# Starting credit on the semaphores of the per-group loop, with every wait on them offset to match

A Trainium2 kernel in raw Bass, reviewed for correctness before it was run.

## The reference

~~~python
import numpy as np
import jax
import jax.numpy as jnp
def _softmax(x, axis=-1):
    return jax.nn.softmax(x, axis=axis)
def _gelu(x):
    return jax.nn.gelu(x, approximate=True)
def _silu(x):
    return jax.nn.silu(x)
def _sigmoid(x):
    return jax.nn.sigmoid(x)
def _layernorm(x, axis=-1, eps=1e-05):
    m = jnp.mean(x, axis=axis, keepdims=True)
    v = jnp.var(x, axis=axis, keepdims=True)
    return (x - m) / jnp.sqrt(v + eps)
def _scatter_add(tgt, idx, src, axis=0):
    return tgt.at[idx].add(src)
def _segment_sum(src, seg, n):
    return jax.ops.segment_sum(src, seg, n)
kernel_name = 'mk_prb_d1_jaxref_r8_002e7b'
def setup_inputs(seed: int=0):
    np.random.seed(seed)
    _w = jnp.asarray
    def _L0_attn_setup():
        import jax, jax.numpy as jnp
        import numpy as np
        D_MODEL = 512
        N_Q = 32
        N_KV = 8
        HD = 128
        SLIDE = 64
        def _gqa_swa_attention(q, k, v, slide):
            B, Hq, N, D = q.shape
            Hkv = k.shape[1]
            G = Hq // Hkv
            qg = q.reshape(B, Hkv, G, N, D)
            scale = 1.0 / jnp.sqrt(jnp.asarray(D, q.dtype))
            s = jnp.einsum('bhgnd,bhmd->bhgnm', qg, k) * scale
            i = jnp.arange(N)[:, None]
            j = jnp.arange(N)[None, :]
            mask = j <= i
            if slide > 0:
                mask = mask & (i - j < slide)
            s = jnp.where(mask[None, None, None], s, jnp.asarray(-jnp.inf, s.dtype))
            p = jax.nn.softmax(s, axis=-1)
            o = jnp.einsum('bhgnm,bhmd->bhgnd', p, v)
            return o.reshape(B, Hq, N, D)
        key = jax.random.key(seed)
        ks = jax.random.split(key, 5)
        std = 0.01
        x = jax.random.normal(ks[0], (2, 256, D_MODEL), dtype=jnp.float32)
        wq = jax.random.normal(ks[1], (N_Q * HD, D_MODEL), dtype=jnp.float32) * std
        wk = jax.random.normal(ks[2], (N_KV * HD, D_MODEL), dtype=jnp.float32) * std
        wv = jax.random.normal(ks[3], (N_KV * HD, D_MODEL), dtype=jnp.float32) * std
        wo = jax.random.normal(ks[4], (D_MODEL, N_Q * HD), dtype=jnp.float32) * std
        return {'x': x, 'wq': wq, 'wk': wk, 'wv': wv, 'wo': wo}
    _L0_attn_in = _L0_attn_setup()
    def _L0_ffn_setup():
        import jax, jax.numpy as jnp
        import numpy as np
        TOP_K = 2
        key = jax.random.key(seed)
        k0, k1, k2 = jax.random.split(key, 3)
        B, S, D, H, E = (4, 256, 512, 512, 8)
        sc = 1.0 / np.sqrt(D).astype(np.float32)
        x = jax.random.normal(k0, (B, S, D), dtype=jnp.float32)
        W_gate = jax.random.normal(k1, (D, E), dtype=jnp.float32) * sc
        b_gate = jnp.zeros((E,), dtype=jnp.float32)
        W_e = jax.random.normal(k2, (E, D, H), dtype=jnp.float32) * sc
        b_e = jnp.zeros((E, H), dtype=jnp.float32)
        return {'x': x, 'W_gate': W_gate, 'b_gate': b_gate, 'W_e': W_e, 'b_e': b_e}
    _L0_ffn_in = _L0_ffn_setup()
    _d = {'L0_attn_x': _L0_attn_in['x'], 'L0_attn_wq': _L0_attn_in['wq'], 'L0_attn_wk': _L0_attn_in['wk'], 'L0_attn_wv': _L0_attn_in['wv'], 'L0_attn_wo': _L0_attn_in['wo'], 'L0_ffn_W_gate': _L0_ffn_in['W_gate'], 'L0_ffn_b_gate': _L0_ffn_in['b_gate'], 'L0_ffn_W_e': _L0_ffn_in['W_e'], 'L0_ffn_b_e': _L0_ffn_in['b_e']}
    _x0 = _d['L0_attn_x']
    _d['L0_attn_x'] = jax.random.normal(jax.random.fold_in(jax.random.key(seed), 1), (2, 512, 512), dtype=_x0.dtype)
    del _x0
    return _d
def reference(L0_attn_x, L0_attn_wq, L0_attn_wk, L0_attn_wv, L0_attn_wo, L0_ffn_W_gate, L0_ffn_b_gate, L0_ffn_W_e, L0_ffn_b_e):
    def _L0_attn_ref(x, wq, wk, wv, wo):
        import jax, jax.numpy as jnp
        import numpy as np
        D_MODEL = 512
        N_Q = 32
        N_KV = 8
        HD = 128
        SLIDE = 64
        def _gqa_swa_attention(q, k, v, slide):
            B, Hq, N, D = q.shape
            Hkv = k.shape[1]
            G = Hq // Hkv
            qg = q.reshape(B, Hkv, G, N, D)
            scale = 1.0 / jnp.sqrt(jnp.asarray(D, q.dtype))
            s = jnp.einsum('bhgnd,bhmd->bhgnm', qg, k) * scale
            i = jnp.arange(N)[:, None]
            j = jnp.arange(N)[None, :]
            mask = j <= i
            if slide > 0:
                mask = mask & (i - j < slide)
            s = jnp.where(mask[None, None, None], s, jnp.asarray(-jnp.inf, s.dtype))
            p = jax.nn.softmax(s, axis=-1)
            o = jnp.einsum('bhgnm,bhmd->bhgnd', p, v)
            return o.reshape(B, Hq, N, D)
        B, N, _ = x.shape
        q = (x @ wq.T).reshape(B, N, N_Q, HD).transpose(0, 2, 1, 3)
        k = (x @ wk.T).reshape(B, N, N_KV, HD).transpose(0, 2, 1, 3)
        v = (x @ wv.T).reshape(B, N, N_KV, HD).transpose(0, 2, 1, 3)
        o = _gqa_swa_attention(q, k, v, SLIDE)
        o = o.transpose(0, 2, 1, 3).reshape(B, N, N_Q * HD)
        return o @ wo.T
    def _L0_ffn_ref(x, W_gate, b_gate, W_e, b_e):
        import jax, jax.numpy as jnp
        import numpy as np
        TOP_K = 2
        logits = x @ W_gate + b_gate
        _, top_idx = jax.lax.top_k(logits, TOP_K)
        y_all = jax.nn.relu(jnp.einsum('bsd,edh->bseh', x, W_e) + b_e)
        y = jnp.take_along_axis(y_all, top_idx[..., None], axis=2)
        return y.mean(axis=2)
    x = L0_attn_x
    xn = _layernorm(x, axis=-1)
    x = x + _L0_attn_ref(xn, L0_attn_wq, L0_attn_wk, L0_attn_wv, L0_attn_wo) + _L0_ffn_ref(xn, L0_ffn_W_gate, L0_ffn_b_gate, L0_ffn_W_e, L0_ffn_b_e)
    return x
_drawn_inputs = setup_inputs
def setup_inputs(seed=0):
    import zlib
    import numpy as np
    out = dict(_drawn_inputs(seed))
    spreads = {'L0_ffn_b_gate': (0.0, 0.1), 'L0_ffn_b_e': (0.0, 0.1)}
    factors = {'L0_attn_wq': 8.0, 'L0_attn_wk': 8.0, 'L0_attn_wv': 3.003, 'L0_attn_wo': 2.969}
    for name, (base, spread) in spreads.items():
        noise = np.random.default_rng([zlib.crc32(name.encode()), seed]).standard_normal(out[name].shape)
        drawn = base * np.exp(spread * noise) if base else spread * noise
        out[name] = jnp.asarray(drawn.astype(out[name].dtype))
    for name, factor in factors.items():
        out[name] = (out[name] * factor).astype(out[name].dtype)
    return out
~~~

## The kernel before

This version passed the check below.

~~~python
import concourse.bass as bass
from concourse import mybir
from contextlib import ExitStack
P = 128
NB, NTOK, DM = 2, 512, 512
T = NB * NTOK // P
TB = NTOK // P
KC = DM // P
HD = 128
HG = 4
G = 8
W = 64
NJ = NTOK // W
KCOLS = W + NTOK
NEG = -3.0e38
EPS = 1e-5
ITEMS = 16
CHUNKS = 7
SLOT = [0, 1, 2, 0, 1, 2, 1]
def build(nc, x, wq, wk, wv, wo, wg, bg, we, be, out):
    fp32 = mybir.dt.float32
    f32r = mybir.dt.float32r
    u32 = mybir.dt.uint32
    ALU = mybir.AluOpType
    ACT = mybir.ActivationFunctionType
    AX = mybir.AxisListType
    SCALE = float(HD) ** -0.5
    ctx = ExitStack()
    with ctx:
        def sb(name, shape, dt=fp32):
            return ctx.enter_context(nc.sbuf_tensor(name, shape, dt))
        def pair(name, shape):
            return sb(name + "_hi", shape, f32r), sb(name + "_lo", shape, f32r)
        def sem(name):
            return ctx.enter_context(nc.semaphore(name))
        xT = pair("xT", [P, KC, T * P])
        w_kv = pair("w_kv", [P, 2, KC, P])
        w_q = pair("w_q", [P, HG, KC, P])
        w_e = pair("w_e", [P, KC, DM])
        w_o = pair("w_o", [P, HG, DM])
        stage = sb("stage", [P, 3, 1024])
        kT = pair("kT", [P, NB, KCOLS])
        vT = sb("vT", [P, NB, KCOLS])
        v = pair("v", [P, NB * NJ, HD])
        qT = pair("qT", [P, NJ, HG, W])
        sm = sb("sm", [P, 2, 4, P])
        pr = sb("pr", [P, 2, 4, P])
        pT = pair("pT", [P, 2, HG, W])
        oT = pair("oT", [P, HG, P])
        acc = sb("acc", [P, T, DM])
        y = sb("y", [P, DM])
        be_b = sb("be_b", [P, DM])
        ident = sb("ident", [P, P])
        mask = sb("mask", [P, 2, P])
        wg_f = sb("wg_f", [P, KC, G])
        wg_s = pair("wg_s", [P, KC, G])
        bg_b = sb("bg_b", [P, G])
        iota_e = sb("iota_e", [P, G])
        stats = sb("stats", [P, T, 6])
        mv = sb("mv", [P, T, 2])
        ve = sb("ve", [P, T])
        sd = sb("sd", [P, T])
        rs = sb("rs", [P, T])
        tmp = sb("tmp", [P, T])
        lg = sb("lg", [P, T, G])
        top = sb("top", [P, T, 8])
        topi = sb("topi", [P, T, 8], u32)
        topf = sb("topf", [P, T, 2])
        eq = sb("eq", [P, T, 2, G])
        gate = sb("gate", [P, G, T])
        gate_g = sb("gate_g", [P, T])
        nmax = sb("nmax", [P, 2, 4])
        rsum = sb("rsum", [P, 2, 4])
        rinv = sb("rinv", [P, 4])
        carry = sb("carry", [P, 1])
        def bank(name):
            return ctx.enter_context(nc.psum_tensor(name, [P, 512], fp32))
        p_item = [bank("p_item0"), bank("p_item1")]
        p_s = [bank("p_s0"), bank("p_s1")]
        p_pt, p_o, p_out, p_y = bank("p_pt"), bank("p_o"), bank("p_out"), bank("p_y")
        x_in = [sem(f"x_in{i}") for i in range(T)]
        small_in = sem("small_in")
        w_in = [sem(f"w_in{i}") for i in range(3)]
        be_in = sem("be_in")
        w_split = sem("w_split")
        consts = sem("consts")
        wg_hi_done, wg_done = sem("wg_hi_done"), sem("wg_done")
        pool_chain = sem("pool_chain")
        split_hi = sem("split_hi")
        ln_var, ln_sd, ln_xn = sem("ln_var"), sem("ln_sd"), sem("ln_xn")
        ln_t, ln_hi, ln_lo, ln_lg = sem("ln_t"), sem("ln_hi"), sem("ln_lo"), sem("ln_lg")
        lg_read = sem("lg_read")
        dve_chain = sem("dve_chain")
        item_mm = sem("item_mm")
        item_hi = sem("item_hi")
        item_out = sem("item_out")
        s_mm, s_read, s_max = sem("s_mm"), sem("s_read"), sem("s_max")
        p_exp, p_inv, p_norm = sem("p_exp"), sem("p_inv"), sem("p_norm")
        pt_mm, pt_hi, pt_lo = sem("pt_mm"), sem("pt_hi"), sem("pt_lo")
        o_mm, o_hi, o_lo = sem("o_mm"), sem("o_hi"), sem("o_lo")
        out_mm, out_acc = sem("out_mm"), sem("out_acc")
        y_mm, y_bias, y_relu, y_acc = sem("y_mm"), sem("y_bias"), sem("y_relu"), sem("y_acc")
        gate_done = sem("gate_done")
        stored = sem("stored")
        ITEM = [("k", 0), ("k", 1), ("v", 0), ("v", 1)]
        for i in range(HG):
            ITEM += [("q", i), ("t", i)]
        ITEM += [("q", HG + i) for i in range(HG)]
        HI_COUNT = [sum(k != "v" for k, _ in ITEM[:i + 1]) for i in range(ITEMS)]
        Q1 = ITEMS - HG
        F = lambda a: a.bitcast(fp32)
        block = ctx.enter_context(nc.Block())
        @block.sync
        def _(sp):
            for t in range(T):
                sp.dma_start(acc[:, t, :], x[t * P:(t + 1) * P, :]).then_inc(x_in[t], 16)
            sp.dma_start(wg_f[:, :, :], wg.rearrange("(k p) e -> p k e", p=P)).then_inc(small_in, 16)
            sp.dma_start(bg_b[:, :], bg.partition_broadcast(P)).then_inc(small_in, 16)
            with sp.Fori(0, G) as g:
                src = [(stage[:, 0, 0:512], wk[g, :, :]), (stage[:, 0, 512:1024], wv[g, :, :]),
                       (stage[:, 1, :], wq[g, :, 0:1024]), (stage[:, 2, :], wq[g, :, 1024:2048])]
                sp.wait_ge(w_split, g * CHUNKS)
                for dst, s in src[:2]:
                    sp.dma_start(dst, s).then_inc(w_in[0], 16)
                for slot, (dst, s) in enumerate(src[2:]):
                    sp.dma_start(dst, s).then_inc(w_in[1 + slot], 16)
                sp.wait_ge(y_bias, g * T)
                sp.dma_start(be_b[:, :], be[g, :].partition_broadcast(P)).then_inc(be_in, 16)
                late = [we[g, :, 0:1024], we[g, :, 1024:2048], wo[g, :, 0:1024], wo[g, :, 1024:2048]]
                for c, s in zip(range(3, CHUNKS), late):
                    prev = max(i for i in range(c) if SLOT[i] == SLOT[c])
                    sp.wait_ge(w_split, g * CHUNKS + prev + 1)
                    sp.dma_start(stage[:, SLOT[c], :], s).then_inc(w_in[SLOT[c]], 16)
            for t in range(T):
                sp.wait_ge(out_acc, (G - 1) * T + t + 1)
                sp.dma_start(out[t * P:(t + 1) * P, :], acc[:, t, :]).then_inc(stored, 16)
            sp.wait_ge(stored, 16 * T)
        @block.gpsimd
        def _(pool):
            chain = [0]
            def link(ins):
                chain[0] += 1
                ins.then_inc(pool_chain, 1)
                pool.wait_ge(pool_chain, chain[0])
            link(nc.gpsimd.memset(ident[:, :], 0.0))
            link(nc.gpsimd.affine_select(out=ident[:, :], in_=ident[:, :], compare_op=ALU.not_equal, fill=1.0,
                                         base=0, pattern=[[-1, P]], channel_multiplier=1))
            link(nc.gpsimd.memset(mask[:, :, :], 0.0))
            for half in range(2):
                m = mask[half * W:(half + 1) * W, :, :]
                link(nc.gpsimd.affine_select(out=m, in_=m, compare_op=ALU.is_gt, fill=NEG, base=0,
                                             pattern=[[0, 2], [1, P]], channel_multiplier=-1))
                link(nc.gpsimd.affine_select(out=m, in_=m, compare_op=ALU.is_ge, fill=NEG, base=W,
                                             pattern=[[0, 2], [-1, P]], channel_multiplier=1))
            link(nc.gpsimd.memset(mask[:, 0, 0:W], NEG))
            for b in range(NB):
                nc.gpsimd.memset(F(kT[0])[:, b, 0:W], 0.0)
                nc.gpsimd.memset(F(kT[1])[:, b, 0:W], 0.0)
                nc.gpsimd.memset(vT[:, b, 0:W], 0.0)
            nc.gpsimd.iota(iota_e[:, :], pattern=[[1, G]], base=0, channel_multiplier=0,
                           allow_small_or_imprecise_dtypes=True).then_inc(consts, 1)
            pool.wait_ge(consts, 1)
            pool.wait_ge(small_in, 32)
            nc.gpsimd.tensor_copy(wg_s[0][:, :, :], wg_f[:, :, :]).then_inc(wg_hi_done, 1)
            pool.wait_ge(wg_hi_done, 1)
            nc.gpsimd.tensor_tensor(wg_s[1][:, :, :], wg_f[:, :, :], F(wg_s[0])[:, :, :],
                                    ALU.subtract).then_inc(wg_done, 1)
            dst = [[h[:, :, :, :].rearrange("p a k m -> p (a k m)") for h in w_kv],
                   [h[:, 0:2, :, :].rearrange("p a k m -> p (a k m)") for h in w_q],
                   [h[:, 2:4, :, :].rearrange("p a k m -> p (a k m)") for h in w_q],
                   [h[:, 0:2, :].rearrange("p k m -> p (k m)") for h in w_e],
                   [h[:, 2:4, :].rearrange("p k m -> p (k m)") for h in w_e],
                   [h[:, 0:2, :].rearrange("p k m -> p (k m)") for h in w_o],
                   [h[:, 2:4, :].rearrange("p k m -> p (k m)") for h in w_o]]
            PER_SLOT = [3, 3, 2]
            with pool.Fori(0, G) as g:
                seen = [0, 0, 0]
                for c in range(CHUNKS):
                    s = SLOT[c]
                    seen[s] += 2 if c == 0 else 1
                    pool.wait_ge(w_in[s], g * (16 * PER_SLOT[s]) + 16 * seen[s])
                    if c == 0:
                        pool.wait_ge(item_mm, g * ITEMS)
                    if c == 3:
                        pool.wait_ge(y_mm, g * T)
                    if c == 5:
                        pool.wait_ge(out_mm, g * T)
                    hi, lo = dst[c]
                    nc.gpsimd.tensor_tensor(carry[:, :], iota_e[:, 0:1], iota_e[:, 0:1], ALU.add)
                    nc.gpsimd.tensor_copy(hi, stage[:, s, :]).then_inc(split_hi, 1)
                    pool.wait_ge(split_hi, g * CHUNKS + c + 1)
                    nc.gpsimd.tensor_tensor(lo, stage[:, s, :], hi.bitcast(fp32),
                                            ALU.subtract).then_inc(w_split, 1)
        @block.scalar
        def _(act):
            act.wait_ge(ln_var, 1)
            nc.scalar.activation(sd[:, :], ve[:, :], ACT.Sqrt).then_inc(ln_sd, 1)
            for t in range(T):
                act.wait_ge(ln_t, t + 1)
                nc.scalar.copy(xT[0][:, :, t * P:(t + 1) * P],
                               [p_pt, p_o][t % 2][:, :].rearrange("p (k c) -> p k c", k=KC)).then_inc(ln_hi, 1)
            def item(g, i):
                kind, n = ITEM[i]
                if kind == "v":
                    return
                act.wait_ge(item_mm, g * ITEMS + i + 1)
                src = p_item[i % 2]
                if kind == "k":
                    nc.scalar.copy(kT[0][:, n, W:KCOLS], src[:, :]).then_inc(item_hi, 1)
                elif kind == "q":
                    nc.scalar.copy(qT[0][:, :, n % HG, :],
                                   src[:, :].rearrange("p (j q) -> p j q", j=NJ)).then_inc(item_hi, 1)
                else:
                    nc.scalar.copy(v[0][:, 4 * n:4 * n + 4, :],
                                   src[:, :].rearrange("p (j d) -> p j d", j=4)).then_inc(item_hi, 1)
            with act.Fori(0, G) as g:
                for i in range(Q1):
                    item(g, i)
                for s in range(T + 1):
                    if s < T:
                        act.wait_ge(s_max, g * T + s + 1)
                        if s >= 2:
                            act.wait_ge(pt_mm, g * T + s - 1)
                        for c in range(4):
                            e = nc.scalar.activation(pr[:, s % 2, c, :], sm[:, s % 2, c, :], ACT.Exp,
                                                     bias=nmax[:, s % 2, c:c + 1], scale=1.0,
                                                     accum_out=rsum[:, s % 2, c:c + 1])
                        e.then_inc(p_exp, 1)
                    if s == TB - 1:
                        for i in range(Q1, ITEMS):
                            item(g, i)
                    if s >= 1:
                        act.wait_ge(pt_mm, g * T + s)
                        nc.scalar.copy(pT[0][:, :, :, :].rearrange("p j h q -> p (j h q)"),
                                       p_pt[:, :]).then_inc(pt_hi, 1)
                    if s < T:
                        act.wait_ge(y_bias, g * T + s + 1)
                        if s == 0:
                            act.wait_ge(gate_done, g + 1)
                            act.wait_ge(y_acc, g * T)
                        else:
                            act.wait_ge(y_acc, g * T + s)
                        nc.scalar.activation(y[:, :], p_y[:, :], ACT.Relu,
                                             scale=gate_g[:, s:s + 1]).then_inc(y_relu, 1)
                    if s >= 1:
                        act.wait_ge(o_mm, g * T + s)
                        nc.scalar.copy(oT[0][:, :, :].rearrange("p h (j q) -> p j h q", j=2),
                                       p_o[:, :].rearrange("p (j h q) -> p j h q", j=2, h=HG)).then_inc(o_hi, 1)
        @block.vector
        def _(dve):
            chain = [0]
            def link(ins):
                chain[0] += 1
                ins.then_inc(dve_chain, 1)
                dve.wait_ge(dve_chain, chain[0])
            for t in range(T):
                dve.wait_ge(x_in[t], 16)
                nc.vector.bn_stats(stats[:, t, :], acc[:, t, :]).then_inc(dve_chain, 1)
                chain[0] += 1
            dve.wait_ge(dve_chain, chain[0])
            for t in range(T):
                last = nc.vector.bn_aggr(mv[:, t, :], stats[:, t, :])
            link(last)
            nc.vector.tensor_scalar(ve[:, :], mv[:, :, 1], EPS, None, ALU.add).then_inc(ln_var, 1)
            dve.wait_ge(ln_sd, 1)
            link(nc.vector.reciprocal(rs[:, :], sd[:, :]))
            link(nc.vector.tensor_tensor(tmp[:, :], rs[:, :], rs[:, :], ALU.mult))
            link(nc.vector.tensor_tensor(tmp[:, :], tmp[:, :], ve[:, :], ALU.mult))
            link(nc.vector.tensor_scalar(tmp[:, :], tmp[:, :], -0.5, 1.5, ALU.mult, ALU.add))
            link(nc.vector.tensor_tensor(rs[:, :], rs[:, :], tmp[:, :], ALU.mult))
            def xlo(t):
                dve.wait_ge(ln_hi, t + 1)
                hi = xT[0][:, :, t * P:(t + 1) * P]
                nc.vector.tensor_tensor(xT[1][:, :, t * P:(t + 1) * P],
                                        [p_pt, p_o][t % 2][:, :].rearrange("p (k c) -> p k c", k=KC),
                                        F(hi), ALU.subtract).then_inc(ln_lo, 1)
            for t in range(T):
                if t >= 2:
                    dve.wait_ge(ln_t, t - 1)
                nc.vector.tensor_scalar(pr[:, t % 2, :, :].rearrange("p c n -> p (c n)"), acc[:, t, :],
                                        mv[:, t, 0:1], rs[:, t:t + 1],
                                        ALU.subtract, ALU.mult).then_inc(ln_xn, 1)
                if t >= 1:
                    xlo(t - 1)
            xlo(T - 1)
            dve.wait_ge(ln_lg, T)
            dve.wait_ge(small_in, 32)
            nc.vector.tensor_tensor(lg[:, :, :], p_y[:, 0:T * G].rearrange("p (t e) -> p t e", t=T),
                                    bg_b[:, :].unsqueeze(1).to_broadcast([P, T, G]), ALU.add).then_inc(lg_read, 1)
            dve.wait_ge(lg_read, 1)
            for t in range(T):
                last = nc.vector.max(top[:, t, :], lg[:, t, :])
            link(last)
            for t in range(T):
                last = nc.vector.max_index(topi[:, t, :], top[:, t, :], lg[:, t, :])
            link(last)
            link(nc.vector.tensor_copy(topf[:, :, :], topi[:, :, 0:2]))
            dve.wait_ge(consts, 1)
            for t in range(T):
                for k in range(2):
                    last = nc.vector.tensor_scalar(eq[:, t, k, :], iota_e[:, :], topf[:, t, k:k + 1], 0.5,
                                                   ALU.is_equal, ALU.mult)
            link(last)
            link(nc.vector.tensor_tensor(gate[:, :, :].rearrange("p e t -> p t e"), eq[:, :, 0, :],
                                         eq[:, :, 1, :], ALU.add))
            def item(g, i):
                kind, n = ITEM[i]
                src = p_item[i % 2]
                if kind == "v":
                    dve.wait_ge(item_mm, g * ITEMS + i + 1)
                    nc.vector.tensor_copy(vT[:, n, W:KCOLS], src[:, :]).then_inc(item_out, 1)
                    return
                dve.wait_ge(item_hi, g * HI_COUNT[-1] + HI_COUNT[i])
                if kind == "k":
                    nc.vector.tensor_tensor(kT[1][:, n, W:KCOLS], src[:, :], F(kT[0])[:, n, W:KCOLS],
                                            ALU.subtract).then_inc(item_out, 1)
                elif kind == "q":
                    nc.vector.tensor_tensor(qT[1][:, :, n % HG, :], src[:, :].rearrange("p (j q) -> p j q", j=NJ),
                                            F(qT[0])[:, :, n % HG, :], ALU.subtract).then_inc(item_out, 1)
                else:
                    nc.vector.tensor_tensor(v[1][:, 4 * n:4 * n + 4, :],
                                            src[:, :].rearrange("p (j d) -> p j d", j=4),
                                            F(v[0])[:, 4 * n:4 * n + 4, :], ALU.subtract).then_inc(item_out, 1)
            with dve.Fori(0, G) as g:
                dve.wait_ge(y_relu, g * T)
                nc.vector.tensor_copy(gate_g[:, :], gate[:, bass.ds(g, 1), :].rearrange("p o t -> p (o t)")
                                      ).then_inc(gate_done, 1)
                for i in range(Q1):
                    item(g, i)
                for s in range(T + 2):
                    if s < T:
                        dve.wait_ge(s_mm, g * T + s + 1)
                        if s >= 2:
                            dve.wait_ge(p_exp, g * T + s - 1)
                        ps = p_s[s % 2][:, :].rearrange("p (j c) -> p j c", j=2)
                        for jj in range(2):
                            kind = 0 if s % TB == 0 and jj == 0 else 1
                            m = mask[:, kind:kind + 1, :].to_broadcast([P, 2, P])
                            last = nc.vector.scalar_tensor_tensor(
                                sm[:, s % 2, 2 * jj:2 * jj + 2, :],
                                p_s[s % 2][:, jj * 256:jj * 256 + 256].rearrange("p (c n) -> p c n", c=2),
                                SCALE, m, ALU.mult, ALU.add)
                        last.then_inc(s_read, 1)
                        dve.wait_ge(s_read, g * T + s + 1)
                        nc.vector.tensor_reduce(nmax[:, s % 2, :], sm[:, s % 2, :, :], AX.X, ALU.max,
                                                negate=True).then_inc(s_max, 1)
                    if s == TB - 1:
                        for i in range(Q1, ITEMS):
                            item(g, i)
                    if s < T:
                        dve.wait_ge(y_mm, g * T + s + 1)
                        if s == 0:
                            dve.wait_ge(be_in, g * 16 + 16)
                        nc.vector.tensor_tensor(p_y[:, :], p_y[:, :], be_b[:, :], ALU.add).then_inc(y_bias, 1)
                        dve.wait_ge(p_exp, g * T + s + 1)
                        nc.vector.reciprocal(rinv[:, :], rsum[:, s % 2, :]).then_inc(p_inv, 1)
                        dve.wait_ge(p_inv, g * T + s + 1)
                        nc.vector.tensor_tensor(pr[:, s % 2, :, :], pr[:, s % 2, :, :],
                                                rinv[:, :].unsqueeze(2).to_broadcast([P, 4, P]),
                                                ALU.mult).then_inc(p_norm, 1)
                    if 1 <= s <= T:
                        dve.wait_ge(pt_hi, g * T + s)
                        nc.vector.tensor_tensor(pT[1][:, :, :, :].rearrange("p j h q -> p (j h q)"), p_pt[:, :],
                                                F(pT[0])[:, :, :, :].rearrange("p j h q -> p (j h q)"),
                                                ALU.subtract).then_inc(pt_lo, 1)
                    if s >= 2:
                        u = s - 2
                        dve.wait_ge(out_mm, g * T + u + 1)
                        dve.wait_ge(y_acc, g * T + u + 1)
                        nc.vector.tensor_tensor(acc[:, u, :], p_out[:, :], acc[:, u, :], ALU.add).then_inc(out_acc, 1)
                    if s < T:
                        dve.wait_ge(y_relu, g * T + s + 1)
                        if s == 0:
                            dve.wait_ge(out_acc, g * T)
                        nc.vector.tensor_tensor(acc[:, s, :], y[:, :], acc[:, s, :], ALU.add).then_inc(y_acc, 1)
                    if 1 <= s <= T:
                        dve.wait_ge(o_hi, g * T + s)
                        nc.vector.tensor_tensor(oT[1][:, :, :].rearrange("p h (j q) -> p j h q", j=2),
                                                p_o[:, :].rearrange("p (j h q) -> p j h q", j=2, h=HG),
                                                F(oT[0])[:, :, :].rearrange("p h (j q) -> p j h q", j=2),
                                                ALU.subtract).then_inc(o_lo, 1)
        @block.tensor
        def _(pe):
            def product(out_ap, terms):
                n = 0
                for (ah, al), (bh, bl) in terms:
                    for a, b in ((ah, bh), (ah, bl), (al, bh)):
                        n += 1
                        last = nc.tensor.matmul(out_ap, a, b, start=(n == 1), stop=(n == 3 * len(terms)))
                return last
            def cut(halves, *index):
                return halves[0][index], halves[1][index]
            A = slice(None)
            pe.wait_ge(consts, 1)
            for t in range(T):
                pe.wait_ge(ln_xn, t + 1)
                if t >= 2:
                    pe.wait_ge(ln_lo, t - 1)
                for k in range(KC):
                    last = nc.tensor.transpose([p_pt, p_o][t % 2][:, k * P:(k + 1) * P], pr[:, t % 2, k, :], ident[:, :])
                last.then_inc(ln_t, 1)
            pe.wait_ge(wg_done, 1)
            for t in range(T):
                pe.wait_ge(ln_lo, t + 1)
                n = 0
                for k in range(KC):
                    for a in xT:
                        for b in wg_s:
                            n += 1
                            last = nc.tensor.matmul(p_y[:, t * G:(t + 1) * G], a[:, k, t * P:(t + 1) * P], b[:, k, :],
                                                    start=(n == 1), stop=(n == 4 * KC))
                last.then_inc(ln_lg, 1)
            def item(g, i):
                kind, n = ITEM[i]
                dst = p_item[i % 2]
                if i == 0:
                    pe.wait_ge(w_split, g * CHUNKS + 1)
                if i == 4:
                    pe.wait_ge(w_split, g * CHUNKS + 3)
                pe.wait_ge(item_out, g * ITEMS + max(i - 1, 0))
                if kind == "t":
                    b, half = divmod(n, 2)
                    if n % 2 == 0:
                        pe.wait_ge(item_out, g * ITEMS + 3 + b)
                    for c in range(4):
                        j = half * 4 + c
                        last = nc.tensor.transpose(dst[:, c * P:(c + 1) * P], vT[:, b, j * W:j * W + P], ident[:, :])
                else:
                    b = n // HG if kind == "q" else n
                    w, m = {"k": (w_kv, 0), "v": (w_kv, 1), "q": (w_q, n % HG)}[kind]
                    last = product(dst[:, :], [(cut(w, A, m, k, A), cut(xT, A, k, slice(b * NTOK, (b + 1) * NTOK)))
                                               for k in range(KC)])
                last.then_inc(item_mm, 1)
            with pe.Fori(0, G) as g:
                for i in range(Q1):
                    item(g, i)
                for s in range(T + 2):
                    if s < T:
                        b, t = divmod(s, TB)
                        pe.wait_ge(item_out, g * ITEMS + (Q1 if b == 0 else ITEMS))
                        pe.wait_ge(s_read, g * T + max(s - 1, 0))
                        for c in range(4):
                            j, hp = 2 * t + c // 2, c % 2
                            last = product(p_s[s % 2][:, c * P:(c + 1) * P],
                                           [(cut(qT, A, j, slice(2 * hp, 2 * hp + 2), A),
                                             cut(kT, A, b, slice(j * W, j * W + P)))])
                        last.then_inc(s_mm, 1)
                        if s == TB - 1:
                            for i in range(Q1, ITEMS):
                                item(g, i)
                        if s == 0:
                            pe.wait_ge(w_split, g * CHUNKS + 5)
                            pe.wait_ge(lg_read, 1)
                        pe.wait_ge(y_relu, g * T + s)
                        product(p_y[:, :], [(cut(xT, A, k, slice(s * P, (s + 1) * P)), cut(w_e, A, k, A))
                                            for k in range(KC)]).then_inc(y_mm, 1)
                    if 1 <= s <= T:
                        u = s - 1
                        pe.wait_ge(p_norm, g * T + u + 1)
                        pe.wait_ge(pt_lo, g * T + u)
                        for c in range(4):
                            last = nc.tensor.transpose(p_pt[:, c * P:(c + 1) * P], pr[:, u % 2, c, :], ident[:, :])
                        last.then_inc(pt_mm, 1)
                    if s >= 2:
                        u = s - 2
                        if u == 0:
                            pe.wait_ge(w_split, g * CHUNKS + 7)
                        pe.wait_ge(o_lo, g * T + u + 1)
                        pe.wait_ge(out_acc, g * T + u)
                        product(p_out[:, :], [(cut(oT, A, h, A), cut(w_o, A, h, A)) for h in range(HG)]
                                ).then_inc(out_mm, 1)
                    if 1 <= s <= T:
                        u = s - 1
                        b, t = divmod(u, TB)
                        pe.wait_ge(pt_lo, g * T + u + 1)
                        pe.wait_ge(o_lo, g * T + u)
                        for jj in range(2):
                            last = product(p_o[:, jj * 256:(jj + 1) * 256],
                                           [(cut(v, A, b * NJ + 2 * t + jj, A), cut(pT, A, jj, A, A))])
                        last.then_inc(o_mm, 1)
def kernel(**inputs):
    import numpy as np
    import concourse.bacc as bacc
    from concourse.bass_utils import run_bass_kernel_spmd as run
    def arr(name):
        return np.asarray(inputs[name])
    def heads(w, n):
        return np.ascontiguousarray(w.reshape(G, n, HD, KC, P).transpose(0, 4, 1, 3, 2).reshape(G, P, n * KC * HD))
    a = {
        "x": np.ascontiguousarray(arr("L0_attn_x").reshape(NB * NTOK, DM)),
        "wq": heads(arr("L0_attn_wq"), HG),
        "wk": heads(arr("L0_attn_wk"), 1),
        "wv": heads(arr("L0_attn_wv"), 1),
        "wo": np.ascontiguousarray(arr("L0_attn_wo").reshape(DM, G, HG, HD).transpose(1, 3, 2, 0)
                                   .reshape(G, HD, HG * DM)),
        "wg": np.ascontiguousarray(arr("L0_ffn_W_gate")),
        "bg": np.ascontiguousarray(arr("L0_ffn_b_gate")),
        "we": np.ascontiguousarray(arr("L0_ffn_W_e").reshape(G, KC, P, DM).transpose(0, 2, 1, 3)
                                   .reshape(G, P, KC * DM)),
        "be": np.ascontiguousarray(arr("L0_ffn_b_e")),
    }
    nc = bacc.Bacc("TRN2", target_bir_lowering=False, num_devices=1)
    args = [nc.dram_tensor(f"in_{n}", v.shape, mybir.dt.from_np(v.dtype), kind="ExternalInput").ap()
            for n, v in a.items()]
    args.append(nc.dram_tensor("out_0", (NB * NTOK, DM), mybir.dt.float32, kind="ExternalOutput").ap())
    build(nc, *args)
    r = run(nc, [{f"in_{n}": v for n, v in a.items()}], core_ids=[0])
    return r.results[0]["out_0"].reshape(NB, NTOK, DM)
~~~

## The change

Each semaphore by which Pool, ScalarE, VectorE or TensorE passes work to another engine inside the eight-trip group loop now starts with a credit of `FREE` = 1. The engine that produces the signal posts the credit with `sem_inc` as the first thing in its program. Every wait on those semaphores is raised by `FREE`, so the first-trip "buffer is free" waits ask for a real signal instead of zero. The dataflow, buffers and arithmetic stay as they were.

~~~diff
--- before.py
+++ after.py
@@ -15,8 +15,9 @@
 NEG = -3.0e38
 EPS = 1e-5
 ITEMS = 16
 CHUNKS = 7
+FREE = 1
 SLOT = [0, 1, 2, 0, 1, 2, 1]
 def build(nc, x, wq, wk, wv, wo, wg, bg, we, be, out):
     fp32 = mybir.dt.float32
     f32r = mybir.dt.float32r
@@ -118,26 +119,27 @@
             sp.dma_start(bg_b[:, :], bg.partition_broadcast(P)).then_inc(small_in, 16)
             with sp.Fori(0, G) as g:
                 src = [(stage[:, 0, 0:512], wk[g, :, :]), (stage[:, 0, 512:1024], wv[g, :, :]),
                        (stage[:, 1, :], wq[g, :, 0:1024]), (stage[:, 2, :], wq[g, :, 1024:2048])]
-                sp.wait_ge(w_split, g * CHUNKS)
+                sp.wait_ge(w_split, FREE + g * CHUNKS)
                 for dst, s in src[:2]:
                     sp.dma_start(dst, s).then_inc(w_in[0], 16)
                 for slot, (dst, s) in enumerate(src[2:]):
                     sp.dma_start(dst, s).then_inc(w_in[1 + slot], 16)
-                sp.wait_ge(y_bias, g * T)
+                sp.wait_ge(y_bias, FREE + g * T)
                 sp.dma_start(be_b[:, :], be[g, :].partition_broadcast(P)).then_inc(be_in, 16)
                 late = [we[g, :, 0:1024], we[g, :, 1024:2048], wo[g, :, 0:1024], wo[g, :, 1024:2048]]
                 for c, s in zip(range(3, CHUNKS), late):
                     prev = max(i for i in range(c) if SLOT[i] == SLOT[c])
-                    sp.wait_ge(w_split, g * CHUNKS + prev + 1)
+                    sp.wait_ge(w_split, FREE + g * CHUNKS + prev + 1)
                     sp.dma_start(stage[:, SLOT[c], :], s).then_inc(w_in[SLOT[c]], 16)
             for t in range(T):
-                sp.wait_ge(out_acc, (G - 1) * T + t + 1)
+                sp.wait_ge(out_acc, FREE + (G - 1) * T + t + 1)
                 sp.dma_start(out[t * P:(t + 1) * P, :], acc[:, t, :]).then_inc(stored, 16)
             sp.wait_ge(stored, 16 * T)
         @block.gpsimd
         def _(pool):
+            pool.sem_inc(w_split, FREE)
             chain = [0]
             def link(ins):
                 chain[0] += 1
                 ins.then_inc(pool_chain, 1)
@@ -179,21 +181,23 @@
                     s = SLOT[c]
                     seen[s] += 2 if c == 0 else 1
                     pool.wait_ge(w_in[s], g * (16 * PER_SLOT[s]) + 16 * seen[s])
                     if c == 0:
-                        pool.wait_ge(item_mm, g * ITEMS)
+                        pool.wait_ge(item_mm, FREE + g * ITEMS)
                     if c == 3:
-                        pool.wait_ge(y_mm, g * T)
+                        pool.wait_ge(y_mm, FREE + g * T)
                     if c == 5:
-                        pool.wait_ge(out_mm, g * T)
+                        pool.wait_ge(out_mm, FREE + g * T)
                     hi, lo = dst[c]
                     nc.gpsimd.tensor_tensor(carry[:, :], iota_e[:, 0:1], iota_e[:, 0:1], ALU.add)
                     nc.gpsimd.tensor_copy(hi, stage[:, s, :]).then_inc(split_hi, 1)
                     pool.wait_ge(split_hi, g * CHUNKS + c + 1)
                     nc.gpsimd.tensor_tensor(lo, stage[:, s, :], hi.bitcast(fp32),
                                             ALU.subtract).then_inc(w_split, 1)
         @block.scalar
         def _(act):
+            for signal in (item_hi, p_exp, pt_hi, o_hi, y_relu):
+                act.sem_inc(signal, FREE)
             act.wait_ge(ln_var, 1)
             nc.scalar.activation(sd[:, :], ve[:, :], ACT.Sqrt).then_inc(ln_sd, 1)
             for t in range(T):
                 act.wait_ge(ln_t, t + 1)
@@ -202,9 +206,9 @@
             def item(g, i):
                 kind, n = ITEM[i]
                 if kind == "v":
                     return
-                act.wait_ge(item_mm, g * ITEMS + i + 1)
+                act.wait_ge(item_mm, FREE + g * ITEMS + i + 1)
                 src = p_item[i % 2]
                 if kind == "k":
                     nc.scalar.copy(kT[0][:, n, W:KCOLS], src[:, :]).then_inc(item_hi, 1)
                 elif kind == "q":
@@ -217,11 +221,11 @@
                 for i in range(Q1):
                     item(g, i)
                 for s in range(T + 1):
                     if s < T:
-                        act.wait_ge(s_max, g * T + s + 1)
+                        act.wait_ge(s_max, FREE + g * T + s + 1)
                         if s >= 2:
-                            act.wait_ge(pt_mm, g * T + s - 1)
+                            act.wait_ge(pt_mm, FREE + g * T + s - 1)
                         for c in range(4):
                             e = nc.scalar.activation(pr[:, s % 2, c, :], sm[:, s % 2, c, :], ACT.Exp,
                                                      bias=nmax[:, s % 2, c:c + 1], scale=1.0,
                                                      accum_out=rsum[:, s % 2, c:c + 1])
@@ -229,26 +233,28 @@
                     if s == TB - 1:
                         for i in range(Q1, ITEMS):
                             item(g, i)
                     if s >= 1:
-                        act.wait_ge(pt_mm, g * T + s)
+                        act.wait_ge(pt_mm, FREE + g * T + s)
                         nc.scalar.copy(pT[0][:, :, :, :].rearrange("p j h q -> p (j h q)"),
                                        p_pt[:, :]).then_inc(pt_hi, 1)
                     if s < T:
-                        act.wait_ge(y_bias, g * T + s + 1)
+                        act.wait_ge(y_bias, FREE + g * T + s + 1)
                         if s == 0:
-                            act.wait_ge(gate_done, g + 1)
-                            act.wait_ge(y_acc, g * T)
+                            act.wait_ge(gate_done, FREE + g + 1)
+                            act.wait_ge(y_acc, FREE + g * T)
                         else:
-                            act.wait_ge(y_acc, g * T + s)
+                            act.wait_ge(y_acc, FREE + g * T + s)
                         nc.scalar.activation(y[:, :], p_y[:, :], ACT.Relu,
                                              scale=gate_g[:, s:s + 1]).then_inc(y_relu, 1)
                     if s >= 1:
-                        act.wait_ge(o_mm, g * T + s)
+                        act.wait_ge(o_mm, FREE + g * T + s)
                         nc.scalar.copy(oT[0][:, :, :].rearrange("p h (j q) -> p j h q", j=2),
                                        p_o[:, :].rearrange("p (j h q) -> p j h q", j=2, h=HG)).then_inc(o_hi, 1)
         @block.vector
         def _(dve):
+            for signal in (item_out, s_read, s_max, p_inv, p_norm, pt_lo, o_lo, out_acc, y_bias, y_acc, gate_done):
+                dve.sem_inc(signal, FREE)
             chain = [0]
             def link(ins):
                 chain[0] += 1
                 ins.then_inc(dve_chain, 1)
@@ -306,12 +312,12 @@
             def item(g, i):
                 kind, n = ITEM[i]
                 src = p_item[i % 2]
                 if kind == "v":
-                    dve.wait_ge(item_mm, g * ITEMS + i + 1)
+                    dve.wait_ge(item_mm, FREE + g * ITEMS + i + 1)
                     nc.vector.tensor_copy(vT[:, n, W:KCOLS], src[:, :]).then_inc(item_out, 1)
                     return
-                dve.wait_ge(item_hi, g * HI_COUNT[-1] + HI_COUNT[i])
+                dve.wait_ge(item_hi, FREE + g * HI_COUNT[-1] + HI_COUNT[i])
                 if kind == "k":
                     nc.vector.tensor_tensor(kT[1][:, n, W:KCOLS], src[:, :], F(kT[0])[:, n, W:KCOLS],
                                             ALU.subtract).then_inc(item_out, 1)
                 elif kind == "q":
@@ -321,18 +327,18 @@
                     nc.vector.tensor_tensor(v[1][:, 4 * n:4 * n + 4, :],
                                             src[:, :].rearrange("p (j d) -> p j d", j=4),
                                             F(v[0])[:, 4 * n:4 * n + 4, :], ALU.subtract).then_inc(item_out, 1)
             with dve.Fori(0, G) as g:
-                dve.wait_ge(y_relu, g * T)
+                dve.wait_ge(y_relu, FREE + g * T)
                 nc.vector.tensor_copy(gate_g[:, :], gate[:, bass.ds(g, 1), :].rearrange("p o t -> p (o t)")
                                       ).then_inc(gate_done, 1)
                 for i in range(Q1):
                     item(g, i)
                 for s in range(T + 2):
                     if s < T:
-                        dve.wait_ge(s_mm, g * T + s + 1)
+                        dve.wait_ge(s_mm, FREE + g * T + s + 1)
                         if s >= 2:
-                            dve.wait_ge(p_exp, g * T + s - 1)
+                            dve.wait_ge(p_exp, FREE + g * T + s - 1)
                         ps = p_s[s % 2][:, :].rearrange("p (j c) -> p j c", j=2)
                         for jj in range(2):
                             kind = 0 if s % TB == 0 and jj == 0 else 1
                             m = mask[:, kind:kind + 1, :].to_broadcast([P, 2, P])
@@ -340,48 +346,50 @@
                                 sm[:, s % 2, 2 * jj:2 * jj + 2, :],
                                 p_s[s % 2][:, jj * 256:jj * 256 + 256].rearrange("p (c n) -> p c n", c=2),
                                 SCALE, m, ALU.mult, ALU.add)
                         last.then_inc(s_read, 1)
-                        dve.wait_ge(s_read, g * T + s + 1)
+                        dve.wait_ge(s_read, FREE + g * T + s + 1)
                         nc.vector.tensor_reduce(nmax[:, s % 2, :], sm[:, s % 2, :, :], AX.X, ALU.max,
                                                 negate=True).then_inc(s_max, 1)
                     if s == TB - 1:
                         for i in range(Q1, ITEMS):
                             item(g, i)
                     if s < T:
-                        dve.wait_ge(y_mm, g * T + s + 1)
+                        dve.wait_ge(y_mm, FREE + g * T + s + 1)
                         if s == 0:
                             dve.wait_ge(be_in, g * 16 + 16)
                         nc.vector.tensor_tensor(p_y[:, :], p_y[:, :], be_b[:, :], ALU.add).then_inc(y_bias, 1)
-                        dve.wait_ge(p_exp, g * T + s + 1)
+                        dve.wait_ge(p_exp, FREE + g * T + s + 1)
                         nc.vector.reciprocal(rinv[:, :], rsum[:, s % 2, :]).then_inc(p_inv, 1)
-                        dve.wait_ge(p_inv, g * T + s + 1)
+                        dve.wait_ge(p_inv, FREE + g * T + s + 1)
                         nc.vector.tensor_tensor(pr[:, s % 2, :, :], pr[:, s % 2, :, :],
                                                 rinv[:, :].unsqueeze(2).to_broadcast([P, 4, P]),
                                                 ALU.mult).then_inc(p_norm, 1)
                     if 1 <= s <= T:
-                        dve.wait_ge(pt_hi, g * T + s)
+                        dve.wait_ge(pt_hi, FREE + g * T + s)
                         nc.vector.tensor_tensor(pT[1][:, :, :, :].rearrange("p j h q -> p (j h q)"), p_pt[:, :],
                                                 F(pT[0])[:, :, :, :].rearrange("p j h q -> p (j h q)"),
                                                 ALU.subtract).then_inc(pt_lo, 1)
                     if s >= 2:
                         u = s - 2
-                        dve.wait_ge(out_mm, g * T + u + 1)
-                        dve.wait_ge(y_acc, g * T + u + 1)
+                        dve.wait_ge(out_mm, FREE + g * T + u + 1)
+                        dve.wait_ge(y_acc, FREE + g * T + u + 1)
                         nc.vector.tensor_tensor(acc[:, u, :], p_out[:, :], acc[:, u, :], ALU.add).then_inc(out_acc, 1)
                     if s < T:
-                        dve.wait_ge(y_relu, g * T + s + 1)
+                        dve.wait_ge(y_relu, FREE + g * T + s + 1)
                         if s == 0:
-                            dve.wait_ge(out_acc, g * T)
+                            dve.wait_ge(out_acc, FREE + g * T)
                         nc.vector.tensor_tensor(acc[:, s, :], y[:, :], acc[:, s, :], ALU.add).then_inc(y_acc, 1)
                     if 1 <= s <= T:
-                        dve.wait_ge(o_hi, g * T + s)
+                        dve.wait_ge(o_hi, FREE + g * T + s)
                         nc.vector.tensor_tensor(oT[1][:, :, :].rearrange("p h (j q) -> p j h q", j=2),
                                                 p_o[:, :].rearrange("p (j h q) -> p j h q", j=2, h=HG),
                                                 F(oT[0])[:, :, :].rearrange("p h (j q) -> p j h q", j=2),
                                                 ALU.subtract).then_inc(o_lo, 1)
         @block.tensor
         def _(pe):
+            for signal in (item_mm, s_mm, pt_mm, o_mm, out_mm, y_mm):
+                pe.sem_inc(signal, FREE)
             def product(out_ap, terms):
                 n = 0
                 for (ah, al), (bh, bl) in terms:
                     for a, b in ((ah, bh), (ah, bl), (al, bh)):
@@ -413,16 +421,16 @@
             def item(g, i):
                 kind, n = ITEM[i]
                 dst = p_item[i % 2]
                 if i == 0:
-                    pe.wait_ge(w_split, g * CHUNKS + 1)
+                    pe.wait_ge(w_split, FREE + g * CHUNKS + 1)
                 if i == 4:
-                    pe.wait_ge(w_split, g * CHUNKS + 3)
-                pe.wait_ge(item_out, g * ITEMS + max(i - 1, 0))
+                    pe.wait_ge(w_split, FREE + g * CHUNKS + 3)
+                pe.wait_ge(item_out, FREE + g * ITEMS + max(i - 1, 0))
                 if kind == "t":
                     b, half = divmod(n, 2)
                     if n % 2 == 0:
-                        pe.wait_ge(item_out, g * ITEMS + 3 + b)
+                        pe.wait_ge(item_out, FREE + g * ITEMS + 3 + b)
                     for c in range(4):
                         j = half * 4 + c
                         last = nc.tensor.transpose(dst[:, c * P:(c + 1) * P], vT[:, b, j * W:j * W + P], ident[:, :])
                 else:
@@ -436,10 +444,10 @@
                     item(g, i)
                 for s in range(T + 2):
                     if s < T:
                         b, t = divmod(s, TB)
-                        pe.wait_ge(item_out, g * ITEMS + (Q1 if b == 0 else ITEMS))
-                        pe.wait_ge(s_read, g * T + max(s - 1, 0))
+                        pe.wait_ge(item_out, FREE + g * ITEMS + (Q1 if b == 0 else ITEMS))
+                        pe.wait_ge(s_read, FREE + g * T + max(s - 1, 0))
                         for c in range(4):
                             j, hp = 2 * t + c // 2, c % 2
                             last = product(p_s[s % 2][:, c * P:(c + 1) * P],
                                            [(cut(qT, A, j, slice(2 * hp, 2 * hp + 2), A),
@@ -448,33 +456,33 @@
                         if s == TB - 1:
                             for i in range(Q1, ITEMS):
                                 item(g, i)
                         if s == 0:
-                            pe.wait_ge(w_split, g * CHUNKS + 5)
+                            pe.wait_ge(w_split, FREE + g * CHUNKS + 5)
                             pe.wait_ge(lg_read, 1)
-                        pe.wait_ge(y_relu, g * T + s)
+                        pe.wait_ge(y_relu, FREE + g * T + s)
                         product(p_y[:, :], [(cut(xT, A, k, slice(s * P, (s + 1) * P)), cut(w_e, A, k, A))
                                             for k in range(KC)]).then_inc(y_mm, 1)
                     if 1 <= s <= T:
                         u = s - 1
-                        pe.wait_ge(p_norm, g * T + u + 1)
-                        pe.wait_ge(pt_lo, g * T + u)
+                        pe.wait_ge(p_norm, FREE + g * T + u + 1)
+                        pe.wait_ge(pt_lo, FREE + g * T + u)
                         for c in range(4):
                             last = nc.tensor.transpose(p_pt[:, c * P:(c + 1) * P], pr[:, u % 2, c, :], ident[:, :])
                         last.then_inc(pt_mm, 1)
                     if s >= 2:
                         u = s - 2
                         if u == 0:
-                            pe.wait_ge(w_split, g * CHUNKS + 7)
-                        pe.wait_ge(o_lo, g * T + u + 1)
-                        pe.wait_ge(out_acc, g * T + u)
+                            pe.wait_ge(w_split, FREE + g * CHUNKS + 7)
+                        pe.wait_ge(o_lo, FREE + g * T + u + 1)
+                        pe.wait_ge(out_acc, FREE + g * T + u)
                         product(p_out[:, :], [(cut(oT, A, h, A), cut(w_o, A, h, A)) for h in range(HG)]
                                 ).then_inc(out_mm, 1)
                     if 1 <= s <= T:
                         u = s - 1
                         b, t = divmod(u, TB)
-                        pe.wait_ge(pt_lo, g * T + u + 1)
-                        pe.wait_ge(o_lo, g * T + u)
+                        pe.wait_ge(pt_lo, FREE + g * T + u + 1)
+                        pe.wait_ge(o_lo, FREE + g * T + u)
                         for jj in range(2):
                             last = product(p_o[:, jj * 256:(jj + 1) * 256],
                                            [(cut(v, A, b * NJ + 2 * t + jj, A), cut(pT, A, jj, A, A))])
                         last.then_inc(o_mm, 1)
~~~

## The check

The check is the build for the chip, then a run in the instruction-level simulator with its race detector on. The run must end, and the outputs must be finite and agree with the reference within bounds. The ways it can end:

A. it passes
B. a data race: two accesses to the same memory (SBUF, PSUM or DRAM) that nothing orders, a PSUM bank conflict among them
C. a semaphore race: a wait that different increments can meet, or an increment or clear that is not ordered with a wait and can change what the wait sees
D. deadlock or hang: instructions wait on each other for ever, whether the build finds the cycle, the simulator stops, or the run times out
E. NaN or inf turns up in an output or on the way
F. wrong values: finite, but they differ from the reference by more than the check allows
G. a read of memory that was never written or still holds another tile's data, or an access out of bounds
H. the build refuses the kernel: no space, an operand or instruction that the hardware rules do not allow, or a check of the builder such as low-precision accumulation
I. the chip stops the program with an error

## The review, before the run

No compute instruction, DMA or access pattern changes. The change is a set of credits and a set of offsets, so the main risk is a mismatch between the two.

**Credits against waits.** Credits are posted on 23 semaphores.
- Pool: `w_split`.
- ScalarE: `item_hi, p_exp, pt_hi, o_hi, y_relu`.
- VectorE: `item_out, s_read, s_max, p_inv, p_norm, pt_lo, o_lo, out_acc, y_bias, y_acc, gate_done`.
- TensorE: `item_mm, s_mm, pt_mm, o_mm, out_mm, y_mm`.

Every wait on these was checked, program by program.
- Sync: `w_split` twice, `y_bias`, and `out_acc` before the stores. All carry `FREE`.
- Pool: `item_mm`, `y_mm`, `out_mm`. All shifted.
- ScalarE: `item_mm`, `s_max`, both `pt_mm` waits, `y_bias`, `gate_done`, both `y_acc` branches, `o_mm`. All shifted.
- VectorE: `item_mm`, `item_hi`, both `y_relu`, `s_mm`, both `p_exp`, `s_read`, `y_mm`, `p_inv`, `pt_hi`, `out_mm`, `y_acc`, `out_acc`, `o_hi`. All shifted.
- TensorE: `w_split` at +1, +3, +5 and +7, three `item_out` waits, `s_read`, `y_relu`, `p_norm`, both `pt_lo`, both `o_lo`, `out_acc`. All shifted.

The waits left alone are on `x_in`, `w_in`, `be_in`, `split_hi`, `lg_read`, `small_in`, `consts`, `wg_hi_done`, `wg_done`, the `ln_*` group, the chains and `stored`. None of these gets a credit. No semaphore is credited without shifted waits, and none is shifted without a credit.

**Final values.**
- `w_split` ends at 1 + 8·7 = 57. The last TensorE wait is 1 + 49 + 7 = 57, and the last Sync wait (c = 6, prev = 4) is 55.
- `item_mm` ends at 129, and the last wait is 1 + 112 + 16 = 129.
- `item_hi` counts 14 per trip and ends at 113, against a last wait of 1 + 98 + 14 = 113.
- `out_acc` ends at 65, and the last store waits for 1 + 56 + 8 = 65.
- `gate_done` ends at 9, and the last wait is 1 + 7 + 1 = 9.

**Deadlock.** Each `sem_inc` stands before any wait in its engine's program: `pool.sem_inc(w_split, FREE)` precedes the Pool chain, and the three `for signal in (...)` loops open their blocks. The credits therefore depend on nothing. Sync posts no credit and needs none. First-trip waits such as `sp.wait_ge(w_split, FREE + g * CHUNKS)` and `pe.wait_ge(y_relu, FREE + g * T + s)` at zero are met by the credit alone. After that, value and threshold are both the old ones plus one.

**Semaphore race.** This deserves the least trust: one semaphore now receives a standalone increment and completion increments. The Trainium skill's PSUM page warns that a sequencer increment placed after an engine instruction can fire before that instruction completes. Here the order is the safe one, because the credit precedes every engine instruction that increments the same semaphore.

Credit and completions also come from the same engine, so a completion cannot stand in for a missing credit. For `w_split`, the first completion also needs Sync to see the credit, issue the DMA and raise `w_in`. For `item_out`, TensorE must see the credit before it multiplies the first item.

**Data races.** Every old ordering edge survives with the same producing instruction. The formerly trivial zero waits only add ordering. Reuse of `p_item`, `p_s`, `p_pt`, `p_o`, `p_y`, `stage`, `pr`, `sm` and the weight buffers is guarded at the same relative counts. An example is `pe.wait_ge(item_out, FREE + g * ITEMS + max(i - 1, 0))` for the two item banks.

**Build.** `FREE + g * T` puts the integer on the left of a loop value, so the expression type must accept reversed addition. Zero-offset waits now need an addition, which adds at most a few register values per engine. `sem_inc` is a new call here. These are small risks.

**Numerics and uninitialised reads.** These are unchanged. The initial memsets, the masks and the split arithmetic are untouched.

Chances: A 86%, B 1%, C 6%, D 2%, E 0.5%, F 0.5%, G 0.5%, H 3%, I 0.5%.

Forecast: A

## The result

The version passed the check.

## Which parts matter

Each of these was run through the same check:

- the change without its part at lines 233 to 313 (from `act.wait_ge(pt_mm, g * T + s)`) of the kernel before: read memory that it had not written, or went out of bounds ("RuntimeError: Attempt to read data for psum tensor p_item0 (id: 1) accessed memory that's uninitialized")
- the change without its part at lines 362 to 424 (from `dve.wait_ge(pt_hi, g * T + s)`) of the kernel before: read memory that it had not written, or went out of bounds ("RuntimeError: Attempt to read data for sbuf tensor w_kv_hi (id: 8) accessed memory that's uninitialized")
- the change without its part at lines 440 to 476 (from `pe.wait_ge(item_out, g * ITEMS + (Q1 if b == 0 else ITEMS))`) of the kernel before: failed with a data race ("RaceCondition: Single-core race (core 0) / READ(w_e_hi) without proper synchronization with prior op WRITE(w_e_hi) which is Pool instruction #36, but this READ is only synchronized with Pool instructions through #34. / Prior Instruction I-233 :  PL TensorCopy out=[dt.float32r@w_e_hi_set+1024:[[2048, 128], [1, 1024]]] in=[dt.float32@stage_set+1024:[[3072, 128], [1, 1024]]]  update:S[split_hi]++1")

## Why

The pass rests on one balance. Each of the 23 credited semaphores starts one higher, and every wait on it asks for one more. Every wait that asked for more than zero before is therefore met at the same producing instruction as in the earlier passing version, and a wait that asked for zero is met by the credit. The three runs with a part left out break this balance at known places, and each fails.

**First weight tiles.** TensorE's first item is held by `pe.wait_ge(w_split, FREE + g * CHUNKS + 1)`, which is 2 on the first trip: Pool's credit plus the chunk 0 split that fills `w_kv`. With lines 362 to 424 reverted, that wait is 1 and the credit alone meets it. TensorE's credits are gone in that run too, so Pool, which waits for `item_mm` at `FREE + g * ITEMS` = 1 before it writes chunk 0, is still held. TensorE then reads `w_kv_hi` before Pool can write it, and the tool reports that tensor as uninitialised.

**Item banks.** VectorE reads `p_item0` for item 0 after `dve.wait_ge(item_hi, FREE + g * HI_COUNT[-1] + HI_COUNT[i])`, which is 2: ScalarE's credit plus its copy of item 0. With lines 233 to 313 reverted, the wait is 1 and ScalarE's credit meets it. VectorE's own credits are also missing there. TensorE waits for `item_out` at `FREE` + 0 = 1 before it writes the bank, and only VectorE's item 0 can raise `item_out`. VectorE therefore reads a bank that nothing has written, which is the reported failure on `p_item0`.

**Expert weights.** `pe.wait_ge(w_split, FREE + g * CHUNKS + 5)` asks for the credit and chunks 0 to 4. With lines 440 to 476 reverted, 5 is reached after the credit and only four splits. Chunk 4 fills the second half of `w_e`. The reported write is to `w_e_hi_set+1024` from `stage_set+1024`, and slot 1 feeding the second half of `w_e` is chunk 4. In the code each chunk issues three Pool computations: the `carry` add, the copy and the subtract. An order that stops at #34 and a copy at #36 fits an order that ends with chunk 3.

**Start.** Each `sem_inc` stands ahead of every wait in its engine's program, so no credit depends on another engine. If Pool's credit were missing, Sync's `sp.wait_ge(w_split, FREE + g * CHUNKS)` would stand before the DMAs that raise `w_in`. Pool's wait on `w_in` stands before the split that raises `w_split`, so the two would wait for each other. This slip was not run.

**Shared semaphore.** A credit and the completions of one semaphore come from the same engine, with the credit first. Sync, for instance, cannot load the weights for the first split until it has seen Pool's credit. The pass shows that the race detector accepted this.

**End.** Producer totals meet the last waits exactly: `out_acc` reaches 65 against `FREE + (G - 1) * T + t + 1` = 65, and `w_split` reaches 57 against 57.

**Not settled.** Each left-out part holds many lines, and a run reports only its first failure. The runs do not show that each shifted wait matters alone. For example, `item_out` at `Q1` would release the first scores before VectorE has finished item 11, a `v` transpose that those scores do not read. The parts in Sync, Pool, the upper ScalarE program and the middle of the VectorE program were not run separately.

## On a chip

The credits assume that every semaphore is zero when the program starts, and no line of this kernel clears one; a leftover count would act as a second credit. The Trainium skill's PSUM page says that a sequencer-only increment does not wait for earlier engine work to complete, which is harmless here because each credit precedes its engine's first computation. No chip run is shown.

## The review in hindsight

The forecast was right. What decided it was listing the credited semaphores per engine and checking every wait program by program: "No semaphore is credited without shifted waits, and none is shifted without a credit." The left-out runs confirm that this balance is what counts, since each breaks it for some semaphores and fails.

Closing the semaphore-race doubt by producer was also sound: "Credit and completions also come from the same engine". The largest doubt was placed there, at 6%, and the check reported nothing.

One limit is real. Exact final values were worked out for five semaphores only, and the other eighteen rest on reading the thresholds. The review also did not say how a partial shift would show itself. Working item 0 through with one unshifted wait would have shown that a credit alone then releases the read of `p_item0` or of `w_kv_hi`.

## What to carry to other kernels

When a semaphore is given a starting credit, list every wait on it in every engine's program and check that all of them moved by the same amount. A wait left behind can be released one event early, which showed here as a data race and, where an engine's credits were missing too, as a read of unwritten memory. Post each credit from the engine that makes the signal, ahead of all its waits, and compare the total of increments with the last wait.
